# A change to a kernel

A Trainium2 kernel in raw Bass. Each change is traced through the code before it is run; then its result is given, and at the end why.

## The inputs

From the reference program:

~~~python
kernel_name = 'mk_gnn_ffn_d1_gnn_r8_0ffe34'
~~~

The reference program's inputs, by name, type and shape:

~~~text
x: float32 [6250, 256]
src: int32 [100000]
dst: int32 [100000]
L0_gnn_W: float32 [256, 256]
L0_gnn_att_src: float32 [8, 32]
L0_gnn_att_dst: float32 [8, 32]
L0_gnn_bias: float32 [256]
L0_gnn_ln_scale: float32 [256]
L0_gnn_ln_bias: float32 [256]
L0_ffn_W_gat: float32 [256, 16]
L0_ffn_att_src: float32 [4, 4]
L0_ffn_att_dst: float32 [4, 4]
L0_ffn_b_gat: float32 [16]
L0_ffn_ln_gamma: float32 [16]
L0_ffn_ln_beta: float32 [16]
L0_ffn_W1: float32 [4, 256, 512]
L0_ffn_b1: float32 [4, 512]
L0_ffn_W2: float32 [4, 512, 256]
L0_ffn_b2: float32 [4, 256]
L0_ffn_edge_index: int32 [2, 131072]
~~~

## The kernel

This version passes the check below. Parts that the changes do not touch are left out, as marked.

~~~python
import concourse.bass as bass
from concourse import mybir
from contextlib import ExitStack
N = 6250
T = 49
NP = T * 128
D = 256
BLK = 128
CH = 4
NSL = 4
CG = 8
HB = 512
# ... lines 13 to 16 left out
class Tick:
    def __init__(self, sem):
        self.sem, self.n = sem, 0
    def one(self):
        self.n += 1
        return self.sem, 1
    def now(self):
        return self.sem, self.n
class Graph:
    pass
def build(nc, x_d, src_d, dst_d, W_d, as_d, ad_d, bias_d, lns_d, lnb_d, Wg_d, gas_d, gad_d, bg_d, gam_d, bet_d,
          W1_d, b1_d, W2_d, b2_d, ei_d, out_d):
    f32, i32, u32, i16, u16, f16, b16 = (mybir.dt.float32, mybir.dt.int32, mybir.dt.uint32, mybir.dt.int16, mybir.dt.uint16,
# ... lines 30 to 34 left out
    with ctx:
        def sb(name, shape, dt=f32):
            return ctx.enter_context(nc.sbuf_tensor(name, shape, dt))
# ... lines 38 to 41 left out
        def sems(names):
            return [sem(n) for n in names.split()]
        flags = sb("flags", [1, 16], i32)
        g1, g2 = Graph(), Graph()
        g1.n, g1.E, g1.J, g1.H, g1.C = 1, 100000, 782, 8, 32
        g2.n, g2.E, g2.J, g2.H, g2.C = 2, 131072, 1024, 4, 4
        for q in (g1, g2):
# ... lines 49 to 55 left out
            q.table = nc.dram_tensor(f"table{q.n}", (NP, q.P), f32).ap()
# ... lines 57 to 66 left out
        J1, K1, NC1 = g1.J, g1.K, g1.NCH
# ... lines 68 to 72 left out
        g1.idx = idx1f[:, 0:NC1].bitcast(u32)
        g2.idx = sb("idx2", [128, NC2], u32)
# ... lines 75 to 79 left out
        x_f = sb("x_sb", [128, T * D])
        x_sb = x_f[:, :].rearrange("p (t d) -> p t d", d=D)
        acc1 = big[:, :].rearrange("p (t r) -> p t r", r=g1.R)
        acc2f = sb("acc2", [128, (T + 1) * g2.AR])
        acc2 = acc2f[:, :].rearrange("p (t r) -> p t r", r=g2.AR)
        xT = acc1
        early = sb("early", [128, 4608])
        Wt = early[:, 0:512].rearrange("p (k d) -> p k d", k=2)
        attB = early[:, 512:1024].rearrange("p (k d) -> p k d", k=2)
        fold = early[:, 1024:1536].rearrange("p (k d) -> p k d", k=2)
        xn = early[:, 1536:2048].rearrange("p (k d) -> p k d", k=2)
        xTb = early[:, 2048:2560].rearrange("p (s k n) -> p s k n", s=2, k=2)
# ... lines 92 to 97 stand in the diff
        b2B = sb("b2B", [128, 4, D])
        b1c = sb("b1c", [128, 4, 4])
        iota = sb("iota", [128, 128])
        ident = sb("ident", [128, 128])
        ident16 = sb("ident16", [128, 128], b16)
# ... lines 103 to 105 left out
        rmask = sb("rmask", [128, 1])
        epsc = sb("epsc", [128, 1])
        iota16 = sb("iota16", [128, NC2], f16)
        cnt, tot, pre, nch, dd, off = (sb(n, [128, T]) for n in ("cnt", "tot", "pre", "nch", "dd", "off"))
        junk = sb("junk", [128, 2 * T])
# ... lines 111 to 118 left out
        mv1 = sb("mv1", [128, T, 2])
        rs1 = sb("rs1", [128, T])
# ... lines 121 to 127 stand in the diff
        Sall = sb("Sall", [128, 3072])
        Sb = Sall[:, 0:2048].rearrange("p (s c n) -> p s c n", s=NSL, c=CH)
# ... lines 130 to 132 left out
        ST1 = STb[:, :].bitcast(b16).rearrange("p (s c n) -> p s c n", s=2, c=CG)
        G1 = Gb[:, :, :, :].rearrange("p s c r -> p (s c r)").rearrange("p (s c r) -> p s c r", s=2, c=CG)
        tab31f = early[:, 0:1200].bitcast(b16)
# ... lines 136 to 139 left out
        bst = Sall[:, 392:392 + 6 * T].rearrange("p (t w) -> p t w", w=6)
# ... lines 141 to 147 left out
        pbank = [pb(f"pb{i}", [128, 512]) for i in range(8)]
# ... lines 149 to 191 left out
        tabw = g2.dl[:, 600:984].bitcast(b16).rearrange("p (s n) -> p s n", s=2)
# ... lines 193 to 201 left out
        l_e1, l_e2, l_x, l_w, l_row, l_blk, l_tm1, l_tml1, l_tm2, l_tml2 = sems(
            "l_e1 l_e2 l_x l_w l_row l_blk l_tm1 l_tml1 l_tm2 l_tml2")
# ... lines 204 to 210 stand in the diff
        xs = {n: sem("x_" + n) for n in ("v", "p", "z", "m", "go_p", "end_p")}
        l_g = sems("l_g0 l_g1")
        l_d1, s_dlT, v_oT, p_tp, a_w32, p_ad, v_z, a_ex, v_msg, p_sum, v_add = sems(
            "l_d1 s_dlT v_oT p_tp a_w32 p_ad v_z a_ex v_msg p_sum v_add")
        l_dr = sems("l_dr0 l_dr1")
        s_bF, v_mk, p_mk, s_dg, p_tot2, s_tm2, s_tails, s_base, p_ps, v_pk = sems(
# ... lines 217 to 223 stand in the diff
        tail2 = dict(zip(names2.split(), sems(" ".join(n + "z" for n in names2.split()))))
        main2["l_g"], tail2["l_g"] = sems("l_gg0 l_gg1 l_gg2"), sems("l_gz0 l_gz1 l_gz2")
        main2["l_dr"], tail2["l_dr"] = sems("l_dq0 l_dq1"), sems("l_dz0 l_dz1")
        p_d2, a_d2, l_d2 = sems("p_d2 a_d2 l_d2")
        l_w1, l_y = sems("l_w10 l_w11"), sems("l_y0 l_y1 l_y2")
        p_up, a_gel, p_dn, v_y = sems("p_up a_gel p_dn v_y")
        s_sc, a_sc, v_out, l_o = sems("s_sc a_sc v_out l_o")
        l_yr = sems("l_yr0 l_yr1 l_yr2 l_yr3 l_yr4 l_yr5")
        DONE2 = SECT[0] * W2
        def sort_order():
            yield 2000, [("keys",)]
# ... lines 235 to 294 left out
        for bi, (_, gi) in enumerate(blk):
# ... lines 296 to 306 left out
        def sp_tile_map(sp, q, made, value, lt, ll):
            sp.wait_ge(made, value)
            for w in range(2):
                for k in range(q.K):
                    sp.dma_start(q.tm_d[(w * q.K + k) * 128:(w * q.K + k + 1) * 128].rearrange("(p o) -> p o", o=1),
                                 tci[:, w, k:k + 1]).then_inc(lt, 16)
            sp.wait_ge(lt, 16 * 2 * q.K)
            sp.dma_start(q.tm, q.tm_d.rearrange("(a n) -> a n", a=1)).then_inc(ll, 16)
        def sp_ffn(sp, op):
            if op[0] == "weights":
                ei = op[1]
                s = ei % 2
                if ei >= 2:
# ... lines 320 to 329 stand in the diff
                sp.dma_start(W2s[:, s, :, :], W2_d[ei].rearrange("(f p) d -> p f d", p=128)).then_inc(l_w1[s], 16)
            if op[0] == "down":
                _, bi, j = op
# ... lines 333 to 358 left out
        def sync_program(sp):
# ... lines 360 to 421 left out
            for k in range(4):
                sp.dma_start(x_sb[:, 12 * k:12 * k + 12, :], xv[:, 12 * k:12 * k + 12, :]).then_inc(l_x2[k], 16)
            sp.wait_ge(s_xz, 1)
            sp.dma_start(x_sb[0:N - 48 * 128, 48, :], x_d[48 * 128:N, :]).then_inc(l_x2[4], 16)
# ... lines 426 to 435 stand in the diff
            sp.wait_ge(l_d2, 32)
            for step in ffn_steps[0:PRE2]:
                for op in step:
                    sp_ffn(sp, op)
            sp_edges2(sp, main2, 0, SECT[0], 0, True)
            reg = sp.alloc_register("sp_tail")
            for n in range(NSEC):
                sp.wait_ge(s_tails, NSEC)
                sp.load([reg], flags[0:1, 4 + n:5 + n])
                with sp.If_ne(reg, 0):
                    sp.wait_ge(main2["v_ad"], DONE2)
# ... lines 447 to 481 left out
        def g_true_peaks(g, q, flagged, ready):
            reg = g.alloc_register(f"g_peak{q.n}")
            rows = (big if q.n == 1 else early)[:, 0:q.NCH * q.H].rearrange("p (c h) -> p c h", h=q.H)
            g.wait_ge(s_flag, flagged)
            g.load([reg], flags[0:1, q.n:q.n + 1])
            with g.If_ne(reg, 0):
                g.wait_ge(s_ready, ready)
                g.wait_ge(l_ta[q.n - 1], 16)
                for c in range(q.NCH):
                    g.indirect_dma_start(out=rows[:, c, :], out_offset=None, in_=q.asrc,
                                         in_offset=bass.IndirectOffsetOnAxis(ap=q.idx[:, c:c + 1], axis=0)).then_inc(
                        l_tg[q.n - 1], 16)
            g.free_register(reg)
# ... lines 495 to 500 stand in the diff
                    c = i * W2 + k
                    g.indirect_dma_start(out=Gt2[s][:, k, :], out_offset=None, in_=g2.table,
                                         in_offset=bass.IndirectOffsetOnAxis(ap=g2.idx[:, c:c + 1], axis=0)).then_inc(m["l_g"][s], 16)
        def pool_program(g):
            imp = dict(allow_small_or_imprecise_dtypes=True)
            g.iota(iota[:, :], [[1, 128]], base=0, channel_multiplier=0, **imp).then_inc(s_c, 1)
            g.iota(pidx[:, :], [[128, 9]], base=0, channel_multiplier=1, **imp).then_inc(s_c, 1)
# ... lines 508 to 514 stand in the diff
            g.affine_select(out=rmask[:, :], in_=ones[:, 0:1], compare_op=ALU.is_gt, fill=0.0, base=N - 48 * 128,
                            pattern=[[0, 1]], channel_multiplier=-1).then_inc(s_c, 1)
# ... lines 517 to 525 left out
            with g.If_ne(reg, 0):
# ... lines 527 to 529 left out
                for j in range(J1):
                    g.indirect_dma_start(out=slots1, out_offset=bass.IndirectOffsetOnAxis(ap=bI1.bitcast(u32)[:, j:j + 1], axis=0),
                                         in_=payu[:, j, :], in_offset=None, bounds_check=BLK * NC1 - 1,
# ... lines 533 to 536 left out
            g.wait_ge(l_h[0], 16 * 25)
            g.wait_ge(l_h[1], 16 * 24)
            for i in range(NG1):
                for k in range(CG):
                    c = i * CG + k
                    if i >= 2 and k % 4 == 0:
# ... lines 543 to 553 stand in the diff
                g.wait_ge(s_tails, NSEC)
                g.load([reg], flags[0:1, 4 + n:5 + n])
                with g.If_ne(reg, 0):
                    g.wait_ge(main2["v_ad"], DONE2)
                    g_edges2(g, tail2, SECT[n], SECT[n + 1], SECT[0])
            g.free_register(reg)
        def a_features(a, q, i, m, rs, nb):
            if i < T:
# ... lines 562 to 572 stand in the diff
                if m2 >= 2:
                    a.wait_ge(l_h[m2 % 2], 16 * (m2 // 2))
                a.copy(hrow[:, m2 % 2, 0:q.R], pbank[2 + m2 % 2][:, 0:q.R]).then_inc(a_hc, 1)
        def a_sort(a, op):
            if op[0] == "onehots":
# ... lines 578 to 583 left out
                a.activation(Ad[n], iota16[:, 0:128], ACT.Abs, scale=-1.0, bias=laneF[:, j:j + 1]).then_inc(a_av, 1)
                a.wait_ge(a_av, 2 * j + 1)
                a.activation(Av[n], Ad[n], ACT.Relu, scale=nuF[:, j:j + 1], bias=uF[:, j:j + 1]).then_inc(a_av, 1)
        def a_ffn(a, op):
            if op[0] == "up" and op[3] == 1:
                _, bi, f, _ = op
# ... lines 590 to 594 left out
                a.activation(hh[:, bi % 2, f, 0:nt * 128], pbank[b][:, 0:nt * 128], ACT.Gelu,
                             bias=b1c[:, ei, f:f + 1]).then_inc(a_gel, 1)
        def a_edges2(a, m, lo, hi, base, fill, tag):
# ... lines 598 to 611 left out
            for i in range(lo, hi + 2):
                for u in range(4):
                    if u == 0 and lo <= i - 1 < hi:
                        r = i - 1 - base
                        a.wait_ge(m["v_z"], 4 * r + 4)
                        a.activation(Gt2[(i - 1) % 3][:, :, 16:20], z2[(i - 1) % 2], ACT.Exp).then_inc(m["a_ex"], 1)
# ... lines 618 to 623 left out
                            nf += 1
# ... lines 625 to 631 stand in the diff
            for i in range(T + 2):
                a_features(a, g1, i, i, rs1, nb1)
            for i in range(NG1 + 1):
                if i >= 1:
                    e = i - 1
                    a.wait_ge(v_z, 4 * e + 4)
                    a.activation(G1[:, e % 2, :, 256:264], z1b[:, e % 2, :, :], ACT.Exp).then_inc(a_ex, 1)
                if i < NG1:
# ... lines 640 to 642 left out
                    a.copy(S1[:, i % 2, :, :].rearrange("p c n -> p (c n)"), pbank[0][:, :].bitcast(b16)).then_inc(a_w32, 1)
# ... lines 644 to 646 left out
            for h, (kn, rows) in enumerate(((4, 128), (4, 128), (1, NC2 - 1024))):
# ... lines 648 to 679 stand in the diff
            for step in ffn_steps[0:PRE2]:
                for op in step:
                    a_ffn(a, op)
            a.wait_ge(s_tab, 2)
            a.wait_ge(l_tml2, 16)
            a_edges2(a, main2, 0, SECT[0], 0, True, "b")
            reg = a.alloc_register("a_tail")
            for n in range(NSEC):
                a.wait_ge(s_tails, NSEC)
                a.load([reg], flags[0:1, 4 + n:5 + n])
                with a.If_ne(reg, 0):
                    a.wait_ge(main2["v_ad"], DONE2)
# ... lines 692 to 694 left out
            for n in range(1, LATE_OPS + 1):
                if n == LATE_SQRT:
                    a.wait_ge(s_sc, 1)
                    a.activation(late_ct, late_ct, ACT.Sqrt, scale=1.0 / 16, bias=epsc[:, :]).then_inc(a_sc, 1)
                if n == LATE_EXP:
                    a.wait_ge(s_sc, 2)
                    a.activation(late_r1, late_r1, ACT.Exp).then_inc(a_sc, 1)
# ... lines 702 to 704 left out
                at += 2
# ... lines 706 to 712 stand in the diff
        sq = late2[:, 0:784].rearrange("p (t c) -> p t c", t=T)
        sc4 = late2[:, 784:980].rearrange("p (t c) -> p t c", t=T)
# ... lines 715 to 759 stand in the diff
        def p_peaks(pe, q, n):
            H = q.H
            pe.wait_ge(s_pk, 2 * n + 1)
            pe.transpose(pbank[4][0:2 * H, 0:128], small[:, 0:2 * H], ident[:, :]).then_inc(p_pk, 1)
            pe.wait_ge(s_pk, 2 * n + 2)
            pe.matmul(pbank[4][:, 128:128 + 2 * H], ones[0:2 * H, :], small[0:2 * H, 0:2 * H], start=True, stop=True).then_inc(p_pk, 1)
        def peak_views(q):
            H = q.H
            return (Sb[:, 0, 1, 0:1], Sb[:, 0, 1, 8:8 + H],
                    (big if q.n == 1 else early)[:, 0:q.NCH * H].rearrange("p (c h) -> p c h", h=H), Sb[:, 1, 0, :],
                    Sb[:, 2:4, :, :].rearrange("p s c n -> p (s c n)")[:, 0:H * 128].rearrange("p (h n) -> p h n", n=128))
        def p_true_peaks(pe, q, flagged, ready):
            H = q.H
            xd, xr, rows, Z, ZH = peak_views(q)
# ... lines 774 to 817 left out
        def p_ffn(pe, op):
            if op[0] == "up":
                _, bi, f, k = op
# ... lines 821 to 832 left out
            if op[0] == "down":
                _, bi, j = op
# ... lines 835 to 844 left out
        def p_edges2(pe, m, lo, hi, base, fill):
# ... lines 846 to 857 left out
            for i in range(lo, hi + 2):
                for u in range(4):
                    for k in range(CH):
# ... lines 861 to 874 left out
                        if fill:
                            for op in ffn_at(nf):
# ... lines 877 to 883 stand in the diff
            pe.matmul(pbank[2][:, 0:1], ones[:, :], small[:, 0:1], start=True, stop=True).then_inc(p_flag, 1)
            pe.wait_ge(s_flag, 1)
            for i in range(T + 1):
                p_features(pe, g1, Wx1, i, i)
            p_peaks(pe, g1, 0)
            for n, (b, w) in enumerate(((5, 0), (6, 1))):
                z3 = (tmp(4, f32, 896) if w == 0 else tmp(3, f32, 896)).rearrange("p (k n) -> p k n", n=128)
                for h, k0 in enumerate((0, 4)):
                    kn = min(4, K1 - k0)
                    pe.wait_ge(s_map, 1 if n == 0 and h == 0 else 1 + 2 * n + h)
                    for k in range(kn):
                        t = pe.transpose(pbank[b][:, k * 128:k * 128 + 128], z3[:, k0 + k, :], ident[:, :])
# ... lines 896 to 899 left out
            for i in range(NG1 + 1):
# ... lines 901 to 917 left out
                for k in range(CG):
                    c = (i - 1) * CG + k
                    if c >= 0:
# ... lines 921 to 923 left out
                        if c >= 3:
                            pe.wait_ge(v_add, c - 2)
# ... lines 926 to 932 left out
            for k in range(K2):
                n = min(128, NC2 - 128 * k)
# ... lines 935 to 944 stand in the diff
            pe.wait_ge(s_start2, 1)
# ... lines 946 to 948 left out
            p_edges2(pe, main2, 0, SECT[0], 0, True)
            reg = pe.alloc_register("p_tail")
            for n in range(NSEC):
                pe.wait_ge(s_tails, NSEC)
                pe.load([reg], flags[0:1, 4 + n:5 + n])
                with pe.If_ne(reg, 0):
                    pe.wait_ge(main2["v_ad"], DONE2)
# ... lines 956 to 960 left out
        def vector_program(v):
# ... lines 962 to 995 left out
            v.memset(tmp(0, i32), 0).then_inc(s_stage, 1)
# ... lines 997 to 1003 stand in the diff
            v.tensor_copy(bF1, bI1).then_inc(*c.one())
# ... lines 1005 to 1075 left out
            for i in range(T + 2):
                if 0 <= i - 1 < T:
                    m1 = i - 1
# ... lines 1079 to 1082 left out
                if 0 <= i - 2 < T:
                    m2 = i - 2
# ... lines 1085 to 1141 left out
            def rows(i):
# ... lines 1143 to 1185 left out
            for n in range(NC1 - LAG, NC1):
# ... lines 1187 to 1189 left out
            rec = Sall[:, 0:392].rearrange("p (t h) -> p t h", h=8)
            v.memset(x_sb[:, T - 1, :], 0.0).then_inc(s_xz, 1)
            v.wait_ge(v_add, NC1)
            v.tensor_scalar(rec[:, :, :], acc1[:, 0:T, 256:264], 1e-16, None, ALU.add).then_inc(*c.one())
# ... lines 1194 to 1276 stand in the diff
            v.wait_ge(s_ready, 2)
            v_true_peaks(v, g2, True)
            finish_shift(v, c, g2)
            tab2 = g2.tab[:, 0:T * 8].rearrange("p (t w) -> p t w", t=T)
            zo = small4[:, :].rearrange("p (t h) -> p t h", h=4)
            v.tensor_tensor(zo, acc2[:, 0:T, 16:20], tab2[:, :, 0:4], ALU.add).then_inc(*c.one())
# ... lines 1283 to 1285 left out
            v.tensor_tensor(zo, zo, tab2[:, :, 4:8], ALU.subtract).then_inc(s_self, 1)
# ... lines 1287 to 1316 left out
            def col(ap, n):
                return ap.unsqueeze(2).broadcast_to([128, T, n])
            r1, m1, ct = late_r1, late_m1, late_ct
# ... lines 1320 to 1419 left out
        def rstd(v, c, mv, rs, nb, lo, hi, n):
            v.wait_ge(a_rs, n)
            v.reciprocal(rs[:, lo:hi], rs[:, lo:hi]).then_inc(*c.one())
            v.wait_ge(*c.now())
            v.scalar_tensor_tensor(nb[:, lo:hi], mv[:, lo:hi, 0], -1.0, rs[:, lo:hi], ALU.mult, ALU.mult).then_inc(s_nb, 1)
# ... lines 1425 to 1465 left out
        def shift_table(v, c, q, n):
            H = q.H
# ... lines 1468 to 1488 left out
        def finish_shift(v, c, q):
            H = q.H
# ... lines 1491 to 1508 left out
        def v_true_peaks(v, q, own):
            H = q.H
            xd, xr, rows, Z, ZH = peak_views(q)
# ... lines 1512 to 1517 left out
            with v.If_ne(reg, 0):
# ... lines 1519 to 1527 left out
                with v.Fori(0, q.NCH) as i:
# ... lines 1529 to 1544 left out
                    o = q.tab[:, bass.ds(v.snap(rt, min_val=0, max_val=T * 2 * H) + H, H)]
# ... lines 1546 to 1548 left out
                    for n in ("v", "p", "z", "m", "end_p"):
                        v.sem_clear(xs[n])
# ... lines 1551 to 1560 stand in the diff
                v.tensor_tensor(sel2, ident2, ident[:, 64:64 + T], ALU.add).then_inc(*c.one())
                v.memset(pos2, float(2 ** 26)).then_inc(*c.one())
# ... lines 1563 to 1705 left out
            if op[0] == "decode":
                w, step = op[1], op[2]
                R, E, M, L, A, Q = (t.bitcast(i32) for t in dcd)
# ... lines 1709 to 1759 left out
        def v_ffn(v, op):
            if op[0] == "down":
                _, bi, j = op
# ... lines 1763 to 1769 left out
        def v_edges2(v, m, lo, hi, base, fill, tag):
# ... lines 1771 to 1780 left out
            def rows(i, h):
# ... lines 1782 to 1863 left out
        def _(e):
            sync_program(e)
        @block.scalar
        def _(e):
            scalar_program(e)
        @block.vector
        def _(e):
            vector_program(e)
        @block.tensor
        def _(e):
            tensor_program(e)
        @block.gpsimd
        def _(e):
# ... lines 1877 to 1880 left out
def kernel(**inputs):
# ... lines 1882 to 1887 left out
    for name in _INS:
        a = _np.ascontiguousarray(inputs[name])
        arrays[f"in_{name}_dram"] = a
        args.append(nc.dram_tensor(f"in_{name}_dram", a.shape, _mybir.dt.from_np(a.dtype), kind="ExternalInput").ap())
    args.append(nc.dram_tensor("out_0_dram", (N, D), _mybir.dt.float32, kind="ExternalOutput").ap())
# ... lines 1893 to 1895 left out
~~~

## The check

Each version is built for the chip and then run in the instruction-level simulator with its race detector on. The run must end, and the outputs must be finite and agree with the reference within bounds. A version can fail by a data race, a semaphore race, a deadlock, NaN or inf, wrong values, a read of memory that it has not written, or a refusal by the build. The simulator fills memory that was never written with NaN and refuses most reads of bytes that still belong to an earlier tile.

## Change 1, to the kernel above

~~~diff
--- before.py
+++ after.py
@@ -92,6 +92,12 @@
         hrow = early[:, 2560:3088].rearrange("p (s r) -> p s r", s=2)
         Wx1 = early[:, 3088:3632].rearrange("p (k d) -> p k d", k=2)
         biasB, lnsB, lnbB = early[:, 3632:3888], early[:, 3888:4144], early[:, 4144:4400]
+        me, mr, mx = (early[:, 768 * n:768 * n + 768].rearrange("p (s d) -> p s d", s=3) for n in range(3))
+        mx3 = early[:, 2304:2816].rearrange("p (s d) -> p s d", s=2)
+        hrow2 = early[:, 2816:3328].rearrange("p (s t r) -> p s t r", s=2, t=8)
+        bias3, lnb3 = early[:, 4400:4528].bitcast(b16), early[:, 3632:3760].bitcast(b16)
+        b3rest, b3part = early[:, 2048:2304], early[:, 2304:2432].bitcast(b16)
+        ones16 = sb("ones16", [128, 128], b16)
         Wx2 = sb("Wx2", [128, 2, 24])
         gatB = sb("gatB", [128, 2, 16])
         gB = sb("gB", [128, 3, 16])
@@ -121,7 +127,6 @@
         mv2 = sb("mv2", [128, T, 2])
         rs2 = sb("rs2", [128, T])
         nb1 = sb("nb1", [128, T])
-        nb2 = sb("nb2", [128, T])
         asall = sb("asall", [128, T, 8])
         mv3, rs3, nb3 = mv1, rs1, nb1
         Gb = sb("Gb", [128, NSL, CH, g1.R])
@@ -204,7 +209,7 @@
         l_h = sems("l_h0 l_h1")
         s_c, s_v, s_stage, s_cnt, p_tot, s_pair, p_flag, s_flag, s_fold = sems(
             "s_c s_v s_stage s_cnt p_tot s_pair p_flag s_flag s_fold")
-        a_rs, s_mv, s_nb, a_xn, p_tr, v_xT, a_xT, p_ft, a_hc, v_tw = sems("a_rs s_mv s_nb a_xn p_tr v_xT a_xT p_ft a_hc v_tw")
+        a_rs, s_mv, s_nb, a_xn, p_tr, v_xT, p_ft, a_hc, v_tw = sems("a_rs s_mv s_nb a_xn p_tr v_xT p_ft a_hc v_tw")
         s_pk, p_pk, s_map, p_map, s_ready, s_tab = sems("s_pk p_pk s_map p_map s_ready s_tab")
         l_fu, l_su, l_ru, l_tmu, l_tmlu, s_fu, s_pu, s_tu = sems("l_fu l_su l_ru l_tmu l_tmlu s_fu s_pu s_tu")
         l_ta, l_tg = sems("l_ta1 l_ta2"), sems("l_tg1 l_tg2")
@@ -217,7 +222,7 @@
             "s_bF v_mk p_mk s_dg p_tot2 s_tm2 s_tails s_base p_ps v_pk")
         s_lane, v_bv, a_av, p_pl, s_idx2 = sems("s_lane v_bv a_av p_pl s_idx2")
         l_x2 = sems("l_x2_0 l_x2_1 l_x2_2 l_x2_3 l_x2_4")
-        s_xz, a_x1, v_f, a_eu, v_st, a_ln, v_l, s_raw = sems("s_xz a_x1 v_f a_eu v_st a_ln v_l s_raw")
+        s_xz, v_mid, a_mid, p_mid, g_mid, s_g, s_raw = sems("s_xz v_mid a_mid p_mid g_mid s_g s_raw")
         s_self, a_self, s_start2 = sems("s_self a_self s_start2")
         names2 = "v_st v_oh a_tw p_ad v_z a_ex v_ms p_sm v_wh v_ad"
         main2 = dict(zip(names2.split(), sems(" ".join(n + "2" for n in names2.split()))))
@@ -320,10 +325,10 @@
                     sp.wait_ge(p_up, 4 * 13 * (ei - 1))
                 else:
                     sp.wait_ge(s_tab, 2)
-                    sp.wait_ge(a_hc, 2 * T)
-                    sp.wait_ge(p_ft, 2 * T)
-                    sp.wait_ge(l_h[0], 16 * 49)
-                    sp.wait_ge(l_h[1], 16 * 49)
+                    sp.wait_ge(a_mid, len(mid_a))
+                    sp.wait_ge(p_mid, len(mid_p))
+                    sp.wait_ge(l_h[0], 16 * 29)
+                    sp.wait_ge(l_h[1], 16 * 28)
                 sp.dma_start(W1s[:, s, :, :], W1_d[ei].rearrange("(k p) f -> p k f", p=128)).then_inc(l_w1[s], 16)
                 if ei >= 2:
                     sp.wait_ge(p_dn, last_down[13 * (ei - 1) - 1] + 1)
@@ -426,10 +431,11 @@
             sp.wait_ge(a_d2, 3)
             sp.dma_start(dlT2_d[0:1024, :].rearrange("(k p) n -> p k n", p=128), dlT2[:, 0:8, :]).then_inc(l_d2, 16)
             sp.dma_start(dlT2_d[1024:NC2, :], dlT2[0:NC2 - 1024, 8, :]).then_inc(l_d2, 16)
-            for i in range(T):
-                m = T + i
-                sp.wait_ge(a_hc, m + 1)
-                sp.dma_start(g2.table[128 * i:128 * i + 128, :], hrow[:, m % 2, 0:g2.P]).then_inc(l_h[m % 2], 16)
+            for g in range(len(GE)):
+                n = GE[g] - GL[g] + 1
+                sp.wait_ge(a_mid, a_at[("hc", g)])
+                sp.dma_start(g2.table[128 * GL[g]:128 * GE[g] + 128, :].rearrange("(t p) r -> p t r", p=128),
+                             hrow2[:, g % 2, 0:n, :]).then_inc(l_h[g % 2], 16)
             sp_true_peaks(sp, g2, 3, 1 + 1)
             sp_ffn(sp, ("weights", 0))
             sp_ffn(sp, ("weights", 1))
@@ -495,6 +501,9 @@
         def g_edges2(g, m, lo, hi, base):
             for i in range(lo, hi):
                 s, r = i % 3, i - base
+                if m is main2 and i == 2:
+                    g.wait_ge(s_tab, 2)
+                    g.wait_ge(s_start2, 1)
                 if r >= 3:
                     g.wait_ge(m["v_ms"], 6 * (r - 2))
                 for k in range(W2):
@@ -508,7 +517,8 @@
             g.iota(iota16[:, :], [[1, NC2]], base=0, channel_multiplier=0, **imp).then_inc(s_c, 1)
             g.memset(ones[:, :], 1.0).then_inc(s_c, 1)
             g.memset(epsc[:, :], 1e-5).then_inc(s_c, 1)
-            g.wait_ge(s_c, 4)
+            g.memset(ones16[:, :], 1.0).then_inc(s_c, 1)
+            g.wait_ge(s_c, 6)
             for out, op in ((ident, ALU.is_equal), (tri, ALU.is_gt), (ident16, ALU.is_equal)):
                 g.affine_select(out=out[:, :], in_=ones[:, :], compare_op=op, fill=0.0, base=0, pattern=[[1, 128]],
                                 channel_multiplier=-1).then_inc(s_c, 1)
@@ -543,11 +553,31 @@
                         g.wait_ge(p_sum, (i - 2) * CG + k + 4)
                     g.indirect_dma_start(out=G1[:, i % 2, k, :], out_offset=None, in_=g1.table,
                                          in_offset=bass.IndirectOffsetOnAxis(ap=g1.idx[:, c:c + 1], axis=0)).then_inc(l_g[i % 2], 16)
+            gc, t2 = Tick(s_g), off
+            for kind, n in mid_g:
+                mv, rs = (mv2, rs2) if kind == "p2" else (mv3, rs3)
+                o = slice(GL[n], GE[n] + 1)
+                t = junk[:, 0:GE[n] - GL[n] + 1]
+                g.wait_ge(a_mid, a_at[("ex" + kind[1], n)])
+                g.tensor_tensor(t, rs[:, o], rs[:, o], ALU.mult).then_inc(*gc.one())
+                g.wait_ge(*gc.now())
+                g.tensor_scalar(t2[:, o], mv[:, o, 1], 1e-5, -0.5, ALU.add, ALU.mult).then_inc(*gc.one())
+                g.wait_ge(*gc.now())
+                g.tensor_tensor(t, t, t2[:, o], ALU.mult).then_inc(*gc.one())
+                g.wait_ge(*gc.now())
+                g.tensor_scalar(t, t, 1.5, None, ALU.add).then_inc(*gc.one())
+                g.wait_ge(*gc.now())
+                if kind == "p2":
+                    g.tensor_tensor(rs[:, o], rs[:, o], t, ALU.mult).then_inc(g_mid, 1)
+                else:
+                    g.tensor_tensor(rs[:, o], rs[:, o], t, ALU.mult).then_inc(*gc.one())
+                    g.wait_ge(*gc.now())
+                    g.tensor_scalar(t, mv[:, o, 0], -1.0, None, ALU.mult).then_inc(*gc.one())
+                    g.wait_ge(*gc.now())
+                    g.tensor_tensor(nb3[:, o], t, rs[:, o], ALU.mult).then_inc(g_mid, 1)
             g_true_peaks(g, g2, 3, 2)
-            g.wait_ge(s_tab, 2)
-            g.wait_ge(s_start2, 1)
-            g.wait_ge(l_h[0], 16 * 49)
-            g.wait_ge(l_h[1], 16 * 49)
+            g.wait_ge(l_h[0], 16 * 29)
+            g.wait_ge(l_h[1], 16 * 28)
             g_edges2(g, main2, 0, SECT[0], 0)
             reg = g.alloc_register("g_tail")
             for n in range(NSEC):
@@ -562,11 +592,6 @@
                 if m >= 2:
                     a.wait_ge(p_tr, m - 1)
                 a.activation(xn[:, i % 2, :], x_sb[:, i, :], ACT.Identity, scale=rs[:, i:i + 1], bias=nb[:, i:i + 1]).then_inc(a_xn, 1)
-            if q is g2 and 0 <= i - 1 < T:
-                m1 = m - 1
-                a.wait_ge(p_tr, m1 + 1)
-                a.copy(xT[:, i - 1, 0:256].rearrange("p (k n) -> p k n", k=2),
-                       pbank[m1 % 2][:, 0:256].rearrange("p (k n) -> p k n", k=2)).then_inc(a_xT, 1)
             if 0 <= i - 2 < T:
                 m2 = m - 2
                 a.wait_ge(p_ft, m2 + 1)
@@ -625,7 +650,7 @@
             for r in regs:
                 a.free_register(r)
         def scalar_program(a):
-            a.wait_ge(s_c, 9)
+            a.wait_ge(s_c, 10)
             a.wait_ge(s_mv, 1)
             a.activation(rs1[:, 0:T], mv1[:, 0:T, 1], ACT.Sqrt, bias=epsc[:, :]).then_inc(a_rs, 1)
             a.wait_ge(s_nb, 1)
@@ -648,32 +673,40 @@
                 a.wait_ge(p_d2, h + 1)
                 a.copy(dlT2[0:rows, 4 * h:4 * h + kn, :].rearrange("p k n -> p (k n)"),
                        pbank[5 + h][0:rows, 0:128 * kn]).then_inc(a_d2, 1)
-            for i in range(T + 2):
-                if i < T:
+            for kind, i in mid_a:
+                u, g = acc1[:, i, 0:256], i
+                if kind == "a1":
                     a.wait_ge(l_x2[i // 12], 16)
+                    if i >= 3:
+                        a.wait_ge(p_mid, p_at[("A", i - 3)])
+                    a.activation(mx[:, i % 3, :], x_sb[:, i, :], ACT.Identity, scale=rs1[:, i:i + 1], bias=nb1[:, i:i + 1]).then_inc(a_mid, 1)
+                if kind == "e":
+                    a.wait_ge(v_mid, v_at[("u", i)])
+                    a.activation(me[:, i % 3, :], u, ACT.Exp).then_inc(a_mid, 1)
+                if kind == "r":
+                    a.wait_ge(v_mid, v_at[("u", i)])
+                    a.activation(mr[:, i % 3, :], u, ACT.Relu).then_inc(a_mid, 1)
+                if kind in ("ln2", "ln3"):
+                    mv, rs, last = (mv2, rs2, "ag") if kind == "ln2" else (mv3, rs3, "g3")
+                    a.wait_ge(v_mid, v_at[(last, GE[g])])
+                    a.activation(rs[:, GL[g]:GE[g] + 1], mv[:, GL[g]:GE[g] + 1, 1], ACT.Ln, bias=epsc[:, :]).then_inc(a_mid, 1)
+                if kind in ("ex2", "ex3"):
+                    rs = (rs2 if kind == "ex2" else rs3)[:, GL[g]:GE[g] + 1]
+                    a.wait_ge(a_mid, a_at[("ln" + kind[2], g)])
+                    a.activation(rs, rs, ACT.Exp, scale=-0.5).then_inc(a_mid, 1)
+                if kind == "f1":
+                    a.wait_ge(g_mid, g_at[("p3", group_of(i))])
                     if i >= 2:
-                        a.wait_ge(v_f, 5 * (i - 2) + 3)
-                    a.activation(xn[:, i % 2, :], x_sb[:, i, :], ACT.Identity, scale=rs1[:, i:i + 1],
-                                 bias=nb1[:, i:i + 1]).then_inc(a_x1, 1)
-                    a.wait_ge(v_f, v_f_at("u", i))
-                    a.activation(fold[:, i % 2, :], acc1[:, i, 0:256], ACT.Exp).then_inc(a_eu, 1)
-            a.wait_ge(s_mv, 2)
-            a.activation(rs2[:, 0:T], mv2[:, 0:T, 1], ACT.Sqrt, bias=epsc[:, :]).then_inc(a_rs, 1)
-            a.wait_ge(s_nb, 2)
-            for i in range(T + BT + 3):
-                if i < T:
-                    u = acc1[:, i, 0:256]
-                    a.activation(u, u, ACT.Identity, scale=rs2[:, i:i + 1], bias=nb2[:, i:i + 1]).then_inc(a_ln, 1)
-                if 0 <= i - 1 < T and ((i - 1) % BT == BT - 1 or i == T):
-                    g = (i - 1) // BT
-                    lo = g * BT
-                    a.wait_ge(s_mv, 3 + g)
-                    a.activation(rs3[:, lo:i], mv3[:, lo:i, 1], ACT.Sqrt, bias=epsc[:, :]).then_inc(a_rs, 1)
-                if i > BT:
-                    n = i - BT - 1
-                    if n < T and n % BT == 0:
-                        a.wait_ge(s_nb, 3 + n // BT)
-                    a_features(a, g2, n, T + n, rs3, nb3)
+                        a.wait_ge(p_mid, p_at[("tr", i - 2)])
+                    a.activation(mx3[:, i % 2, :], x_sb[:, i, :], ACT.Identity, scale=rs3[:, i:i + 1], bias=nb3[:, i:i + 1]).then_inc(a_mid, 1)
+                if kind == "xt":
+                    a.wait_ge(p_mid, p_at[("tr", i)])
+                    a.copy(xT[:, i, 0:256], pbank[i % 2][:, 0:256]).then_inc(a_mid, 1)
+                if kind == "hc":
+                    a.wait_ge(p_mid, p_at[("ft", GE[g])])
+                    if g >= 2:
+                        a.wait_ge(l_h[g % 2], 16 * (25 - g % 2 + g // 2))
+                    a.copy(hrow2[:, g % 2, 0:GE[g] - GL[g] + 1, 0:20], mid_F(g)[:, :, 0:20]).then_inc(a_mid, 1)
             a.wait_ge(s_self, 1)
             a.activation(acc2[:, 0:T, 16:20], small4[:, :].rearrange("p (t h) -> p t h", h=4), ACT.Exp).then_inc(a_self, 1)
             a.wait_ge(s_start2, 1)
@@ -706,7 +739,6 @@
             for step in ffn_steps[at:]:
                 for op in step:
                     a_ffn(a, op)
-        BT = 7
         LATE_OPS, LATE_SQRT, LATE_EXP = 50, 12, 47
         late2 = Sall
         hk = late2[:, 1472:2256].rearrange("p (t c) -> p t c", t=T)
@@ -715,45 +747,84 @@
         late_r1 = late2[:, 980:1176].rearrange("p (t c) -> p t c", t=T)
         gate = late2[:, 1176:1372].rearrange("p (t c) -> p t c", t=T)
         late_m1, late_ct = late2[:, 1372:1421], late2[:, 1421:1470]
-        def fin_order():
-            for i in range(T + 2):
-                rows = [[("n", i), ("b", i), ("u", i)] if i < T else [], [("e", i - 1), ("s", i - 1)] if 0 <= i - 1 < T else [],
-                        [("st",  i - 2), None, ("ag", i - 2)] if 0 <= i - 2 < T else []]
-                for k in range(3):
-                    for r in rows:
-                        if k < len(r) and r[k]:
-                            yield r[k]
-        fin = list(fin_order())
-        fin_at, nf_ = {}, 0
-        for op in fin:
-            if op[0] in ("n", "b", "u", "e", "s"):
-                nf_ += 1
-                fin_at[op] = nf_
-        def v_f_at(kind, i):
-            return fin_at[(kind, i)]
+        GE = [7, 15, 23, 31, 39, 45, 47, 48]
+        GL = [0] + [e + 1 for e in GE[:-1]]
+        def group_of(i):
+            return next(g for g, e in enumerate(GE) if i <= e)
+        def mid_order():
+            vo, ao, po, go = [], [], [], []
+            ready2, ready3, l_next, t_next, f_next, x_next, b_next = -1, -1, 0, 0, 0, 0, 0
+            late, late2, late3 = [], [], []
+            for k in range(200):
+                row = [[], [], []]
+                if k < T:
+                    row[0] = [("n", k), ("u", k)]
+                if 0 <= k - 2 < T:
+                    row[1] = [("s", k - 2), ("st", k - 2), ("ag", k - 2)]
+                lt = [i for i in range(l_next, min(l_next + (1 if k < T + 2 else 2), T)) if group_of(i) <= ready2]
+                tt = list(range(t_next, l_next))[:2]
+                l_next += len(lt)
+                t_next += len(tt)
+                third = [("l0", i) for i in lt], [("l1", i) for i in lt], [("t3", i) for i in tt], [("g3", i) for i in tt]
+                vo += row[0][0:1] + row[1][0:1] + third[0] + row[0][1:2] + row[1][1:2] + third[1] + third[2] + row[1][2:3] + third[3]
+                for _, i in third[1]:
+                    if i == T - 1:
+                        vo.append(("mk", i))
+                ft = [i for i in range(f_next, min(f_next + (1 if k < T + 2 else 2), T)) if group_of(i) <= ready3]
+                xt = list(range(x_next, f_next))
+                f_next += len(ft)
+                x_next += len(xt)
+                for i in range(0 if k == 0 else k + 2, min(k + 3, T)):
+                    ao.append(("a1", i))
+                    po.append(("A", i))
+                bt = list(range(b_next, min(l_next + 2, T)))
+                b_next += len(bt)
+                if k < T:
+                    ao += [("e", k), ("r", k)]
+                ao += [("f1", i) for i in ft] + [("xt", i) for i in xt]
+                po += [("B", i) for i in bt] + [("tr", i) for i in ft] + [("ft", i) for i in xt]
+                for n, g in [x for x in late if x[0] == k]:
+                    ao.append(("hc", g))
+                    vo += [("ev", g), ("et", g)]
+                late += [(k + 2, group_of(i)) for i in xt if i in GE]
+                if k - 2 in GE:
+                    ao += [("ln2", group_of(k - 2)), ("ex2", group_of(k - 2))]
+                    go.append(("p2", group_of(k - 2)))
+                    late2.append((k + 1, group_of(k - 2)))
+                for i in tt:
+                    if i in GE:
+                        ao += [("ln3", group_of(i)), ("ex3", group_of(i))]
+                        go.append(("p3", group_of(i)))
+                        late3.append((k + 1, group_of(i)))
+                ready2 = max([ready2] + [g for n, g in late2 if n == k])
+                ready3 = max([ready3] + [g for n, g in late3 if n == k])
+                if x_next == T and all(x[0] <= k for x in late):
+                    return vo, ao, po, go
+        mid_v, mid_a, mid_p, mid_g = mid_order()
+        v_at, a_at, p_at, g_at = ({op: n + 1 for n, op in enumerate(o)} for o in (mid_v, mid_a, mid_p, mid_g))
+        def mid_A(i):
+            return pbank[5 + i % 2][:, 0:256]
+        def mid_B(i):
+            return pbank[(7, 4)[i % 2]][:, 0:256]
+        def mid_F(g):
+            return pbank[2 + g % 2][:, 0:24 * (GE[g] - GL[g] + 1)].rearrange("p (t c) -> p t c", c=24)
         def p_features(pe, q, Wx, i, m):
             M = q.F + 2 * q.H
             if i < T:
                 pe.wait_ge(a_xn, m + 1)
                 if m >= 2:
-                    if m - 2 < T:
-                        pe.wait_ge(v_xT, m - 1)
-                    else:
-                        pe.wait_ge(a_xT, m - 1 - T)
+                    pe.wait_ge(v_xT, m - 1)
                 for k in range(2):
                     t = pe.transpose(pbank[m % 2][:, k * 128:k * 128 + 128], xn[:, i % 2, k * 128:k * 128 + 128], ident[:, :])
                 t.then_inc(p_tr, 1)
             if 0 <= i - 1 < T:
                 i1, m1 = i - 1, m - 1
-                if q is g1:
-                    pe.wait_ge(v_xT, m1 + 1)
-                    if m1 == 0:
-                        pe.wait_ge(s_fold, 1)
-                else:
-                    pe.wait_ge(a_xT, m1 + 1 - T)
+                pe.wait_ge(v_xT, m1 + 1)
+                if m1 == 0:
+                    pe.wait_ge(s_fold, 1)
                 if m1 >= 2:
                     pe.wait_ge(v_tw, m1 - 1)
-                col = xT[:, i1, 0:256].rearrange("p (k n) -> p k n", k=2) if q is g2 else xTb[:, i1 % 2, :, :]
+                col = xTb[:, i1 % 2, :, :]
                 for k in range(2):
                     t = pe.matmul(pbank[2 + m1 % 2][:, 0:M], col[:, k, :], Wx[:, k, :], start=k == 0, stop=k == 1)
                 t.then_inc(p_ft, 1)
@@ -877,7 +948,7 @@
                                 p_ffn(pe, op)
                             nf += 1
         def tensor_program(pe):
-            pe.wait_ge(s_c, 9)
+            pe.wait_ge(s_c, 10)
             pe.wait_ge(s_cnt, 1)
             pe.matmul(pbank[0][:, 0:T], ones[:, :], cnt[:, :], start=True, stop=True).then_inc(p_tot, 1)
             pe.matmul(pbank[1][:, 0:T], tri[:, :], cnt[:, :], start=True, stop=True).then_inc(p_tot, 1)
@@ -935,10 +1006,36 @@
                 t = pe.transpose(pbank[5 + k // 4][0:n, 128 * (k % 4):128 * (k % 4) + 128], g2.dl[:, 128 * k:128 * k + n], ident[:, :])
                 if k % 4 == 3 or k == K2 - 1:
                     t.then_inc(p_d2, 1)
-            for i in range(T + 1):
-                if i == 0:
-                    pe.wait_ge(v_add, NC1)
-                p_features(pe, g2, Wx2, i, T + i)
+            pe.wait_ge(a_d2, 3)
+            for kind, i in mid_p:
+                if kind == "A":
+                    pe.wait_ge(a_mid, a_at[("a1", i)])
+                    if i >= 2:
+                        pe.wait_ge(v_mid, v_at[("u", i - 2)])
+                    pe.matmul(mid_A(i), ident[:, :], mx[:, i % 3, :], start=True, stop=False)
+                    pe.matmul(mid_A(i), ones16[:, :], bias3, start=False, stop=True).then_inc(p_mid, 1)
+                if kind == "B":
+                    pe.wait_ge(a_mid, a_at[("a1", i)])
+                    if i >= 2:
+                        pe.wait_ge(v_mid, v_at[("l1", i - 2)])
+                    pe.matmul(mid_B(i), ident[:, :], x_sb[:, i, :], start=True, stop=False)
+                    pe.matmul(mid_B(i), ones16[:, :], lnb3, start=False, stop=True).then_inc(p_mid, 1)
+                if kind == "tr":
+                    pe.wait_ge(a_mid, a_at[("f1", i)])
+                    if i >= 2:
+                        pe.wait_ge(a_mid, a_at[("xt", i - 2)])
+                    for k in range(2):
+                        t = pe.transpose(pbank[i % 2][:, k * 128:k * 128 + 128], mx3[:, i % 2, k * 128:k * 128 + 128], ident[:, :])
+                    t.then_inc(p_mid, 1)
+                if kind == "ft":
+                    g = group_of(i)
+                    pe.wait_ge(a_mid, a_at[("xt", i)])
+                    if i == GL[g] and g >= 2:
+                        pe.wait_ge(v_mid, v_at[("et", g - 2)])
+                        pe.wait_ge(a_mid, a_at[("hc", g - 2)])
+                    for k in range(2):
+                        t = pe.matmul(mid_F(g)[:, i - GL[g], :], xT[:, i, k * 128:k * 128 + 128], Wx2[:, k, :], start=k == 0, stop=k == 1)
+                    t.then_inc(p_mid, 1)
             p_peaks(pe, g2, 1)
             p_true_peaks(pe, g2, 3, 2)
             pe.wait_ge(s_tab, 2)
@@ -997,7 +1094,7 @@
             v.memset(tmp(1, i32), 8191).then_inc(s_stage, 1)
             v.memset(tmp(2, i32), 8191).then_inc(s_stage, 1)
             v.memset(x_sb[:, T - 1, :], 0.0).then_inc(s_stage, 1)
-            v.wait_ge(s_c, 9)
+            v.wait_ge(s_c, 10)
             v.wait_ge(l_e1, 96)
             v.tensor_scalar(bI1, dst1, 7, None, ALU.logical_shift_right).then_inc(*c.one())
             v.wait_ge(*c.now())
@@ -1194,83 +1291,47 @@
             v.wait_ge(*c.now())
             v.reciprocal(rec[:, :, :], rec[:, :, :]).then_inc(*c.one())
             v.wait_ge(*c.now())
-            for kind, i in fin:
-                s = i % 2
-                u = acc1[:, i, 0:256]
+            for kind, i in mid_v:
+                u, g = acc1[:, i, 0:256], i
                 if kind == "n":
                     uh = u.rearrange("p (h c) -> p h c", c=32)
-                    v.tensor_tensor(uh, uh, rec[:, i, :].unsqueeze(2).broadcast_to([128, 8, 32]), ALU.mult).then_inc(v_f, 1)
-                if kind == "b":
-                    v.wait_ge(v_f, fin_at[("n", i)])
-                    v.tensor_tensor(u, u, biasB, ALU.add).then_inc(v_f, 1)
+                    v.tensor_tensor(uh, uh, rec[:, i, :].unsqueeze(2).broadcast_to([128, 8, 32]), ALU.mult).then_inc(v_mid, 1)
                 if kind == "u":
-                    v.wait_ge(v_f, fin_at[("b", i)])
-                    v.wait_ge(a_x1, i + 1)
-                    v.tensor_tensor(u, u, xn[:, s, :], ALU.add).then_inc(v_f, 1)
-                if kind == "e":
-                    v.wait_ge(a_eu, i + 1)
-                    v.tensor_scalar(fold[:, s, :], fold[:, s, :], 1.0, -1.0, ALU.min, ALU.add).then_inc(v_f, 1)
+                    v.wait_ge(v_mid, v_at[("n", i)])
+                    v.wait_ge(p_mid, p_at[("A", i)])
+                    v.tensor_tensor(u, u, mid_A(i), ALU.add).then_inc(v_mid, 1)
                 if kind == "s":
-                    v.wait_ge(v_f, fin_at[("e", i)])
-                    v.scalar_tensor_tensor(u, u, 0.0, fold[:, s, :], ALU.max, ALU.add).then_inc(v_f, 1)
+                    v.wait_ge(a_mid, a_at[("r", i)])
+                    v.scalar_tensor_tensor(u, me[:, i % 3, :], 1.0, mr[:, i % 3, :], ALU.min, ALU.add).then_inc(v_mid, 1)
                 if kind == "st":
-                    v.wait_ge(v_f, fin_at[("s", i)])
-                    v.bn_stats(bst[:, i, :], u).then_inc(v_st, 1)
+                    v.wait_ge(v_mid, v_at[("s", i)])
+                    v.bn_stats(bst[:, i, :], u).then_inc(v_mid, 1)
                 if kind == "ag":
-                    v.wait_ge(v_st, i + 1)
-                    v.bn_aggr(mv2[:, i, :], bst[:, i, :]).then_inc(*((s_mv, 1) if i == T - 1 else c.one()))
-            rstd(v, c, mv2, rs2, nb2, 0, T, 2)
-            ln = [0]
-            lnd = {}
-            nst = 3
-            for i in range(T + BT + 3):
-                rows = []
-                if i < T:
-                    rows.append(("b", i))
-                if 0 <= i - 1 < T:
-                    rows.append(("c", i - 1))
-                for k in range(3):
-                    for what, n in rows:
-                        u = acc1[:, n, 0:256]
-                        if (what, k) == ("b", 0):
-                            v.wait_ge(a_ln, n + 1)
-                            v.tensor_tensor(u, u, lnsB, ALU.mult).then_inc(v_l, 1)
-                            ln[0] += 1
-                            lnd[(n, 0)] = ln[0]
-                        if (what, k) == ("b", 1):
-                            v.wait_ge(v_l, lnd[(n, 0)])
-                            v.tensor_tensor(u, u, lnbB, ALU.add).then_inc(v_l, 1)
-                            ln[0] += 1
-                            lnd[(n, 1)] = ln[0]
-                        if (what, k) == ("b", 2):
-                            v.wait_ge(v_l, lnd[(n, 1)])
-                            if n % 12 == 0:
-                                v.wait_ge(l_x2[n // 12], 16)
-                            v.tensor_tensor(x_sb[:, n, :], x_sb[:, n, :], u, ALU.add).then_inc(v_l, 1)
-                            ln[0] += 1
-                            lnd[(n, 2)] = ln[0]
-                        if (what, k) == ("c", 0):
-                            v.wait_ge(v_l, lnd[(n, 2)])
-                            if n == T - 1:
-                                v.tensor_scalar(x_sb[:, T - 1, :], x_sb[:, T - 1, :], rmask[:, :], None, ALU.mult).then_inc(v_l, 1)
-                                ln[0] += 1
-                                v.wait_ge(v_l, ln[0])
-                            v.bn_stats(bst[:, n, :], x_sb[:, n, :]).then_inc(v_st, 1)
-                        if (what, k) == ("c", 1):
-                            v.wait_ge(v_st, T + n + 1)
-                            last = n % BT == BT - 1 or n == T - 1
-                            v.bn_aggr(mv3[:, n, :], bst[:, n, :]).then_inc(*((s_mv, 1) if last else c.one()))
-                        if (what, k) == ("c", 2) and (n % BT == BT - 1 or n == T - 1):
-                            rstd(v, c, mv3, rs3, nb3, n // BT * BT, n + 1, nst)
-                            nst += 1
-                if i > BT:
-                    m2 = i - BT - 3
-                    if 0 <= m2 < T:
-                        b = 2 + (T + m2) % 2
-                        v.wait_ge(a_hc, T + m2 + 1)
-                        v.tensor_copy(acc2[:, m2, 0:20], pbank[b][:, 0:20]).then_inc(*c.one())
-                        v.tensor_copy(g2.tab[:, 8 * m2:8 * m2 + 4], pbank[b][:, 20:24]).then_inc(v_tw, 1)
-            v.wait_ge(v_tw, 2 * T)
+                    v.wait_ge(v_mid, v_at[("st", i)])
+                    v.bn_aggr(mv2[:, i, :], bst[:, i, :]).then_inc(v_mid, 1)
+                if kind == "l0":
+                    v.wait_ge(g_mid, g_at[("p2", group_of(i))])
+                    v.scalar_tensor_tensor(u, u, mv2[:, i, 0:1], lnsB, ALU.subtract, ALU.mult).then_inc(v_mid, 1)
+                if kind == "l1":
+                    v.wait_ge(v_mid, v_at[("l0", i)])
+                    v.wait_ge(p_mid, p_at[("B", i)])
+                    v.scalar_tensor_tensor(x_sb[:, i, :], u, rs2[:, i:i + 1], mid_B(i), ALU.mult, ALU.add).then_inc(v_mid, 1)
+                if kind == "mk":
+                    v.wait_ge(v_mid, v_at[("l1", i)])
+                    v.tensor_scalar(x_sb[:, i, :], x_sb[:, i, :], rmask[:, :], None, ALU.mult).then_inc(v_mid, 1)
+                if kind == "t3":
+                    v.wait_ge(v_mid, v_at[("mk" if i == T - 1 else "l1", i)])
+                    v.bn_stats(bst[:, i, :], x_sb[:, i, :]).then_inc(v_mid, 1)
+                if kind == "g3":
+                    v.wait_ge(v_mid, v_at[("t3", i)])
+                    v.bn_aggr(mv3[:, i, :], bst[:, i, :]).then_inc(v_mid, 1)
+                if kind == "ev":
+                    v.wait_ge(p_mid, p_at[("ft", GE[g])])
+                    v.tensor_copy(acc2[:, GL[g]:GE[g] + 1, 0:20], mid_F(g)[:, :, 0:20]).then_inc(v_mid, 1)
+                if kind == "et":
+                    v.tensor_copy(g2.tab[:, 0:T * 8].rearrange("p (t w) -> p t w", w=8)[:, GL[g]:GE[g] + 1, 0:4],
+                                  mid_F(g)[:, :, 20:24]).then_inc(v_mid, 1)
+            v.wait_ge(v_mid, len(mid_v))
             v.tensor_copy(asall[:, :, 0:4], acc2[:, 0:T, 16:20]).then_inc(*c.one())
             v.wait_ge(*c.now())
             shift_table(v, c, g2, 1)
@@ -1551,10 +1612,27 @@
                     v.sem_inc(xs["go_p"], 1)
             v.free_register(rt)
             v.free_register(reg)
+        def three_parts(v, c, out, in_):
+            v.tensor_copy(b3part, in_).then_inc(*c.one())
+            v.wait_ge(*c.now())
+            v.tensor_tensor(b3rest, in_, b3part, ALU.subtract).then_inc(*c.one())
+            v.wait_ge(*c.now())
+            v.tensor_scalar(out, b3part, ident[:, 0:1], None, ALU.mult).then_inc(*c.one())
+            v.wait_ge(*c.now())
+            for n in (1, 2):
+                v.tensor_copy(b3part, b3rest).then_inc(*c.one())
+                v.wait_ge(*c.now())
+                v.scalar_tensor_tensor(out, b3part, ident[:, n:n + 1], out, ALU.mult, ALU.add).then_inc(*c.one())
+                if n == 1:
+                    v.tensor_tensor(b3rest, b3rest, b3part, ALU.subtract).then_inc(*c.one())
+                v.wait_ge(*c.now())
         def v_sort(v, c, op, tile_counts):
             ident2 = ident[:, 0:T]
             if op[0] == "keys":
                 v.wait_ge(v_tw, T)
+                v.wait_ge(p_ft, T)
+                three_parts(v, c, bias3, biasB)
+                three_parts(v, c, lnb3, lnbB)
                 v.memset(Z16, 0.0).then_inc(*c.one())
                 v.tensor_copy(tri16, tri[:, :]).then_inc(*c.one())
                 v.scalar_tensor_tensor(selq, ident2, 2048.0, ident[:, 64:64 + T], ALU.mult, ALU.add).then_inc(*c.one())
~~~

### Trace

1. The hunks in order.
   - Views in `early` (4608 columns): `me` 0:768, `mr` 768:1536, `mx` 1536:2304, `mx3` 2304:2816, `hrow2` 2816:3328, `lnb3` 3632:3760, `bias3` 4400:4528, scratch `b3rest` 2048:2304 and `b3part` 2304:2432. New `ones16`; `nb2` removed.
   - Semaphores: `v_mid a_mid p_mid g_mid s_g` replace `a_xT a_x1 v_f a_eu v_st a_ln v_l`.
   - SP: weight waits; eight grouped table stores with new `l_h` totals.
   - Pool: the `i == 2` wait in `g_edges2`, the `ones16` memset, and the Newton step using `junk` and `off`.
   - ACT: the `mid_a` loop. PE: the `mid_p` loop on banks 0-7. DVE: the `mid_v` loop and `three_parts`.
   - Order lists: `mid_order`, `GE`, `GL`. `s_c` goes from 9 to 10.

2. `s_c`: the increments are iota, pidx, iota16, ones, epsc, ones16 = 6, then three affine_selects and rmask = 10. `g.wait_ge(s_c, 6)` and the three waits for 10 match. The declared SBUF sizes grow by 256 - 196 = 60 bytes per partition.

3. `three_parts`. Is `biasB` overwritten while needed? `bias3` is outside it, and the second call writes `lnb3` only after `c` waits that follow the last `biasB` read. The scratch lies in `xTb`; `p_ft >= T` shows the first-layer matmuls are done. Rows 0, 1, 2 hold the three bf16 parts and all others are multiplied by zero, so `ones16.T @ bias3` gives the bias on each partition. Each read-after-write has a `c` wait.

4. Operands. A is an fp32 identity product plus a bf16 product in one start/stop group, 256 columns in one bank. `u` and `l1` each take one PSUM input and SBUF for the rest. Pool touches SBUF only.

5. First trip: PE has A0, A1, A2, B0, B1. A0 and A1 use banks 5 and 6, after `pe.wait_ge(a_d2, 3)` frees the transposes there. A2 waits for `u(0)`, which DVE runs only after `v_add >= NC1`. B in banks 7 and 4, and all later work in banks 0-3, follows A2 on PE, so the first layer's sums are finished.

6. Steady trip, k = 20. DVE has n20, s18, l0(9), u20, st18, l1(9), t3(8), ag18, g3(8). `u20` needs A20, issued at k = 18. `l1(9)` needs B9: at k = 18 `l_next` becomes 8, giving B up to 9. B11 at k = 20 waits for `l1(9)` of the same trip, which does not need B11. A22 waits for `a1(22)` and `u20`; `a1(22)` waits for A19. No cycle.

7. Group delay. GE 7 puts `ln2` at k = 9 and l0(0) at k = 11, then one per trip. t3(7) is at 19 and f1(0) at 21. f1 precedes xt on ACT; xt(i) needs tr(i) of the trip before. Pool takes p2(0), p2(1), p3(0): p2(1) depends on ag(15) at k = 17, which needs no p3(0).

8. Tail. From k = 51 two tiles per trip: l40,41 at 51, l46,47 at 54, l48 at 55. t3(45) is at 54, t3(47) at 55, t3(48) at 56. f1 30,31 at 51, none at 52, 32,33 at 53, 40,41 at 57, 44,45 at 59, 46,47 at 60, 48 at 61. xt(48) and ft(48) are at 62. Could ft(48) wait for an hc(5) placed too late? xt(45) is at 60, so hc(5) and et(5) are at 62, and they need only earlier work. hc(7) is at 64, where the list returns. l1(48) and mk come at 55, before t3(48). No deadlock.

9. Slots. `me`/`mr` slot i % 3: e(i) waits for u(i), after s(i-3) in `mid_v`. `mx`: a1(i) waits for A(i-3). `mx3`: f1(i) waits for tr(i-2). Banks 0/1: tr(i) waits for xt(i-2). A and B wait for u(i-2) and l1(i-2). `x_sb` is overwritten by l1 after B(i), which itself waits for a1(i).

10. Aliases: `rs3` is `rs1`, `nb3` is `nb1`. ln3 and p3 write a group's columns after g3, which follows u, A and a1 of those tiles. Closed.

11. `l_h`: the first layer leaves 25 and 24 stores; four groups each give 29 and 28. hc(2) waits for 16*26 and hc(3) for 16*25, the stores two groups back. A later store of that parity cannot supply the count, since it waits for its own hc. hc writes 20 of 32 columns; the rest holds old, fully written `hrow` and `Wx1` data. `g2.P` is in an omitted line; the store's width must match 32.

12. Arithmetic. `min(exp(u),1)+relu(u)` is ELU plus 1, and the mean subtraction cancels the 1. An exp value above 1 is capped by the min. Then `(u-mean)*lns*rs + (x+lnb)` is the old formula. The Newton step is `y*(1.5-0.5*(var+eps)*y*y)`. Correct.

13. Pool `junk`: p2(1)'s last multiply reads it and p3(0)'s first writes it, with no wait on that multiply. Each Q7 core takes its own 16 partitions and starts the next instruction after its share, per the Trainium skill's GPSIMD page, so the read precedes the write. Inside one Newton step every read of a result follows a `gc` wait.

14. Bank 2 + g % 2 has two readers: hc on ACT and ev/et on DVE, both after `p_at[("ft", GE[g])]`. The removed code had `v.wait_ge(a_hc, T + m2 + 1)` before DVE's read. Nothing now orders hc(g) against ev(g). No bytes conflict, since both read, and ft of g+2 waits for both. But the Trainium skill's PSUM page says two engines' reads of one bank and quadrant collide on the chip. This stays open: a hazard on silicon, without a write for a byte-level race check to find.

15. The early gathers for i = 0, 1 still follow `s_flag >= 3` inside `g_true_peaks` and the full `l_h` totals, so the table is complete. `Gt2`'s placement is left out; it alone could make the delayed wait matter.

16. Ranking: no cycle, lost count or unwritten operand was found. The riskiest access is the paired PSUM read of step 14, possible rather than certain and between reads; the later overwrite is closed by `pe.wait_ge(a_mid, a_at[("hc", g - 2)])` with its `et` partner. A pass is forecast, with a PSUM bank conflict as the main alternative.

Verdict before the run: it passes the check (chance of passing: 63 in 100).

### Result

The version failed with a data race.

~~~text
PsumBankConflict: PSUM bank conflict (core 0): DVE READ(pb2) and the earlier Activation READ(pb2) both use PSUM bank 2, partitions 0-31, and nothing orders them: the earlier instruction is Activation instruction #2488 and engine DVE is only synchronized with Activation instructions through #2477.
Prior Instruction I-6338 : ACT TensorCopy wait:S[p_mid]>=70 out=[dt.float32@early_set+2816:[[4608, 128], [32, 8], [1, 20]]] in=[dt.float32@pb2_set:[[512, 128], [24, 8], [1, 20]]]  update:S[a_mid]++1
Current Instruction I-29398 : DVE TensorCopy wait:S[p_mid]>=70 out=[dt.float32@acc2_set:[[1200, 128], [24, 8], [1, 20]]] in=[dt.float32@pb2_set:[[512, 128], [24, 8], [1, 20]]]  update:S[v_mid]++1
~~~

## Trying a fix

Step 14 found this. For g = 0 the bank is `pb2`: Activation #2488 is `hc`, DVE I-29398 is `ev`, and both wait only for `p_mid` >= 70. DVE knows Activation through #2477. Waiting for `hc` before `ev` orders every group and covers the following `et`.

~~~diff
--- before.py
+++ after.py
@@ -1328,4 +1328,5 @@
                 if kind == "ev":
                     v.wait_ge(p_mid, p_at[("ft", GE[g])])
+                    v.wait_ge(a_mid, a_at[("hc", g)])
                     v.tensor_copy(acc2[:, GL[g]:GE[g] + 1, 0:20], mid_F(g)[:, :, 0:20]).then_inc(v_mid, 1)
                 if kind == "et":
~~~

The count in `a_at` is reached when `hc` completes, so both DVE reads follow it. ACT work ahead of `hc` in its trip needs only DVE work listed before `ev`, including `u` and `l1`, so no cycle appears; `ft` two groups later already waits for both readers. No semaphore or space is added. The remaining risk is a fault that this stop hid, in the tail or in the left-out `Gt2` and weight placements. Chance of passing: 82 in 100.

The patched version failed with a data race.

~~~text
RaceCondition: Single-core race (core 0)
WRITE(junk) without proper synchronization with prior op READ(junk) which is Pool instruction #919, but this WRITE is only synchronized with Pool instructions through #918.
Prior Instruction I-73153 :  PL TensorTensor wait:S[s_g]>=48 out=[dt.float32@rs2_set+40:[[49, 128], [1, 6]]] in=[dt.float32@rs2_set+40:[[49, 128], [1, 6]], dt.float32@junk_set:[[98, 128], [1, 6]]] op=AluOpType.mult  update:S[g_mid]++1
Current Instruction I-73155 :  PL TensorTensor wait:S[a_mid]>=229 out=[dt.float32@junk_set:[[98, 128], [1, 2]]] in=[dt.float32@rs2_set+46:[[49, 128], [1, 2]], dt.float32@rs2_set+46:[[49, 128], [1, 2]]] op=AluOpType.mult  update:S[s_g]++1
~~~

### A second try, on top of the first

The first fault is gone; the next run shows one that it hid. Pool #919 (I-73153), the last multiply of `p2` for group 5 (columns 40 to 45), reads `junk`; I-73155, the first of group 6 (columns 46, 47), writes it, synchronized with Pool through #918. The multiply increments `g_mid`, while the `gc` waits end before it. Its successor's `a_mid` >= 229 wait is for `ex2` of group 6, which needs DVE's `ag(47)` and not the result of group 5, so nothing orders the read. Step 13 noted the missing wait but relied on Pool's program order. The hunk with `mid_g` set this off. Each entry must wait until the entry before it has completed, in `g_mid`, before reusing `junk`; one wait at the loop head covers both kinds.

~~~diff
--- before.py
+++ after.py
@@ -559,4 +559,6 @@
                 o = slice(GL[n], GE[n] + 1)
                 t = junk[:, 0:GE[n] - GL[n] + 1]
+                if g_at[(kind, n)] > 1:
+                    g.wait_ge(g_mid, g_at[(kind, n)] - 1)
                 g.wait_ge(a_mid, a_at[("ex" + kind[1], n)])
                 g.tensor_tensor(t, rs[:, o], rs[:, o], ALU.mult).then_inc(*gc.one())
~~~

Every entry of `mid_g` ends in exactly one `g_mid` increment, so the count before an entry is its place less one, and that increment is Pool's own earlier work: no deadlock and no later increment can supply it. `off` and the columns of `rs` already have their waits. After the loop, DVE's wait for all of `mid_v` includes the last `p3` through `f1(48)`. The remaining doubt lies in the second layer's reuse of `early`, `Gt2` and the weights, which the run may not have reached. Chance of passing: 77 in 100.

The patched version passed the check.

The pass confirms both waits in the simulator; the patched version was not run on a chip. Both faults are cured. Overlap of `hc` with `ev`, and of adjacent `mid_g` entries that nothing else ordered, is given up; separate `junk` columns per entry may also serve. "Each entry must wait" is too strong: `p3(0)` is already ordered after `p2(1)`, since `l0(8)`, which waits for `p2(1)`, precedes `g3(7)`.

## Why change 1 failed

The Trainium skill's PSUM page forbids two engines in one bank and quadrant at once, reads included; it measured ScalarE-read against VectorE-read giving the error and wrong data. Whether these copies overlap on a chip was not run. The removed `v.wait_ge(a_hc, T + m2 + 1)` protected them. For `junk`, the check wants the reader complete before the next write; queue order alone does not satisfy it. All operands of this Pool loop start at partition 0, so each Q7 core keeps to its own 16 partitions and begins the next instruction after its share, as step 13 says. The run therefore does not show that a chip would meet this second fault; the added wait is what the check requires. The earlier kernel had no such Pool loop.

The trace in hindsight. Step 14 found the exact pair, the dropped `a_hc` wait and the rule, then set them aside with "without a write for a byte-level race check to find". That the checker compares only bytes with a write was assumed. The check's text fails a version by a data race and nowhere says that a race needs a write. Step 16 then called the access "possible rather than certain" and ranked a pass above it. The absence of order is fixed by the two wait lists on every schedule; only the overlap varies.

Step 13 asked the right question of `junk` but at the wrong pair. `l0(8)` waits for `g_at[("p2", 1)]`, precedes `g3(7)` in `mid_v`, and `g3(7)` leads to `ln3(0)`, `ex3(0)` and `p3(0)`, so waits order that pair. The short groups at the end break the pattern: `p2(5)` and `p2(6)` enter the list at trips 47 and 49, while `l0(40)`, the first DVE entry to wait for `p2(5)`, comes at 51. Program order on Pool was taken for enough there, and the second run refused it. Walking `mid_g` to its end would have shown this.

To carry over. When a rewrite drops a wait between two engines' accesses to one PSUM bank and quadrant, such as ACT's and DVE's evacuations of one tile, check for an order between them even if both only read, because the rule goes by bank and quadrant and not by bytes written. When a scratch tile is reused, check each adjacent pair of users to the end of the list, where shorter groups can remove an order that the steady trips had.
